# A change to a kernel

A Trainium2 kernel in Tile for eight cores. Each change is traced through the code before it is run; then its result is given, and at the end why.

## The inputs

From the reference program:

~~~python
kernel_name = 'mk_conv_attn_hybrid_d2_conv_nchw384_987a26'
~~~

The reference program's inputs, by name, type and shape, before any split over the cores:

~~~text
x: bfloat16 [4, 384, 32, 32]
L0_conv_w_qkv: bfloat16 [384, 1152]
L0_conv_w_proj: bfloat16 [384, 384]
L0_conv_b_proj: bfloat16 [384]
L0_conv_table_q: bfloat16 [8, 225, 48]
L0_conv_table_k: bfloat16 [8, 225, 48]
L0_conv_table_v: bfloat16 [8, 225, 48]
L1_attn_mem: bfloat16 [64, 384]
L1_attn_qkv_w: bfloat16 [384, 1152]
L1_attn_qkv_b: bfloat16 [1152]
L1_attn_proj_w: bfloat16 [384, 384]
L1_attn_proj_b: bfloat16 [384]
L1_ffn_gate_w: bfloat16 [384, 4]
L1_ffn_gate_b: bfloat16 [4]
L1_ffn_w1: bfloat16 [4, 384, 1536]
L1_ffn_b1: bfloat16 [4, 1536]
L1_ffn_w2: bfloat16 [4, 1536, 384]
L1_ffn_b2: bfloat16 [4, 384]
~~~

## The kernel

This version passes the check below. Parts that the changes do not touch are left out, as marked.

~~~python
import numpy as np
import ml_dtypes
from concourse import mybir
import concourse.bass as bass
from concourse.kernels.custom_comms.mesh import tile_mesh_alltoall_device, tile_mesh_allgather_device
BF = mybir.dt.bfloat16
F32 = mybir.dt.float32
ACT = mybir.ActivationFunctionType
ALU = mybir.AluOpType
AX = mybir.AxisListType
SC = float(48 ** -0.5)
GROUPS = [list(range(8))]
def input_shard_spec():
    s = ("core_a", "core_b", "hbm")
    return {
        "L0_conv_table_q": (s, None, None),
        "L0_conv_table_k": (s, None, None),
        "L0_conv_table_v": (s, None, None),
    }
def _consts():
    bf = ml_dtypes.bfloat16
    p = np.arange(128)
    ident = np.eye(128)
    anti = np.eye(128)[::-1]
    perm = (p[:, None] == (p[None, :] % 4) * 32 + p[None, :] // 4).astype(float)
    pos, sid = (p[:, None] % 64) // 2, p[:, None] % 2
    rsel = np.concatenate([(pos == p[None, :] // 4) & (sid == k) for k in range(2)], 1)
    i32s = np.concatenate([(pos == np.arange(32)[None, :]) & (sid == k) for k in range(2)], 1)
    ones = np.ones((128, 128))
    q = p[:, None]
    c = np.arange(192)[None, :]
    band = (c - 64 <= q) & (q - (c - 64) <= 64)
    first = band & (c >= 64)
    mask = np.where(band, 0, -1e30)
    mask0 = np.where(first, 0, -1e30)
    tie = np.broadcast_to((np.arange(4)[None, :] < np.arange(4)[:, None]).reshape(1, 16), (128, 16))
    cb = np.concatenate([ident, anti, rsel, i32s, ones, perm, mask, np.zeros((128, 64)), tie, mask0, mask], 1).astype(bf)
    ch = np.arange(384)
    gt = (ch[None, :] // 12 == np.arange(32)[:, None]).astype(bf)
    return cb, gt
CO = dict(ident=0, anti=128, rsel=256, i32=512, ones=576, perm=704, mask=832, zero=1024, tie=1088, mask0=1104)
NCB = 1104
def kernel(tc, ins, outs):
    nc = tc.nc
    PE, V, A, G = nc.tensor, nc.vector, nc.scalar, nc.gpsimd
# ... lines 46 to 50 left out
    with tc.sbuf_pool(name="sb", bufs=1) as sb, \
            tc.tile_pool(name="dr", bufs=1, space=bass.MemoryType.DRAM) as dr:
        cnt = [0]
        def S(name, shape, dt, off):
            return sb.tile(shape, dt, name=name, offset=off)
        pool = [None]
        def PS(tag="ps", bufs=None):
            cnt[0] += 1
            return pool[0].tile([128, 1024], F32, name=f"ps{cnt[0]}", tag=tag, bufs=bufs)
        psum0 = tc.psum_pool(name="psA", bufs=4)
        pool[0] = psum0.__enter__()
        def mm(o, l, r, start, stop=False):
            return PE.matmul(o, l, r, start=start, stop=stop, skip_group_check=True)
        o = 0
        cb = S("cb", [128, NCB], BF, o); o += NCB * 2
        small = S("small", [128, 16], F32, o); o += 64
        wqkv = S("wqkv", [128, 3, 1152], BF, o); o += 6912
        wpr = S("wpr", [128, 3, 384], BF, o); o += 2304
# ... lines 69 to 79 left out
        OA = o
        qd = S("qd", [128, 4, 1024], BF, o); o += 8192
        kd = S("kd", [128, 4, 1024], BF, o); o += 8192
        t1c = S("t1c", [128, 2, 1024], BF, o); o += 4096
        t2c = S("t2c", [128, 2, 1024], BF, o); o += 4096
        OB = o
        t1 = S("t1", [128, 8, 4, 16, 32], BF, o); o += 32768
        tvxa = S("tvxa", [128, 2, 1536], BF, o); o += 6144
        t2 = S("t2", [128, 8, 4, 5, 128], BF, o); o += 40960
        OC = o
        vv = S("vv", [128, 32, 64], BF, o); o += 4096
        OT = o
        qz = S("qz", [128, 4, 1024], BF, o)
        kz = S("kz", [128, 4, 1024], BF, o + 8192)
        o += 19456
        OP = o
        xn = S("xn", [128, 3, 4, 1024], BF, o)
        sqj = S("sqj", [128, 2, 1024], BF, o + 24576)
        gmat = S("gmat", [128, 7, 128], F32, OB)
        gts = S("gts", [32, 384], BF, OB + 3584)
        o2 = o + 24576 + 4096
        whd = S("whd", [128, 3, 3, 48], BF, o2); o2 += 864 + 32
        traw = S("traw", [128, 6, 48], BF, o2); o2 += 576
        tvr = S("tvr", [128, 2, 48], BF, o2); o2 += 192
        statd = S("statd", [128, 12, 2, 6], F32, o2); o2 += 576
        mv = S("mv", [128, 12, 2], F32, o2); o2 += 96
        st2 = S("st2", [128, 3, 4, 2], F32, o2); o2 += 96
        grs = S("grs", [128, 4, 2], F32, o2); o2 += 32
        gtmp = S("gtmp", [128, 32], F32, o2); o2 += 128
        bcs = S("bcs", [128, 3, 4, 2], F32, o2); o2 += 96
        tkf = S("tkf", [128, 23, 64], BF, o2); o2 += 2944
        tqp = S("tqp", [128, 23, 64], BF, o2); o2 += 2944
        tk4 = S("tk4", [128, 20, 64, 4], BF, o2); o2 += 10240
        tq4 = S("tq4", [128, 20, 64, 4], BF, o2); o2 += 10240
        tkc = S("tkc", [128, 64, 2], BF, o2); o2 += 256
        tqc = S("tqc", [128, 64, 2], BF, o2); o2 += 256
        vn = S("vn", [128, 32, 48], BF, o2); o2 += 3072
        assert o2 <= o + 65536, o2 - o
        o += 65536
        assert o <= 212800, o
        ident = cb[:, CO["ident"]:CO["ident"] + 128]
        anti = cb[:, CO["anti"]:CO["anti"] + 128]
        ones = cb[:, CO["ones"]:CO["ones"] + 128]
        mask = cb[:, CO["mask"]:CO["mask"] + 192]
        def rsel(rows, side):
            return cb[rows, CO["rsel"] + side * 128:CO["rsel"] + side * 128 + 128]
        def i32s(rows, side):
            return cb[rows, CO["i32"] + side * 32:CO["i32"] + side * 32 + 32]
        x = ins["x"]
        tk = ins["L0_conv_table_k"]
        tq = ins["L0_conv_table_q"]
        tv = ins["L0_conv_table_v"]
        wq = ins["L0_conv_w_qkv"]
        nc.scalar.dma_start(out=gts[:], in_=gt_d[:, :])
        for ct in range(3):
            (nc.sync, nc.scalar, nc.sync)[ct].dma_start(out=xn[:, ct, 0, :], in_=x[0, ct * 128:(ct + 1) * 128].rearrange("c h w -> c (h w)"))
        for i, tt in enumerate((tk, tq, tv)):
            nc.scalar.dma_start(out=traw[:, 2 * i, :], in_=tt[0, 0:128, :])
            nc.scalar.dma_start(out=traw[0:97, 2 * i + 1, :], in_=tt[0, 128:225, :])
        nc.gpsimd.dma_start(out=cb[:], in_=cb_d[:, 0:NCB])
        for b in range(1, 4):
            for ct in range(3):
                nc.sync.dma_start(out=xn[:, ct, b, :], in_=x[b, ct * 128:(ct + 1) * 128].rearrange("c h w -> c (h w)"))
        for j in range(3):
            nc.gpsimd.dma_start(out=whd[:, :, j, :],
                                in_=wq[:, bass.ds(pid * 48 + j * 384, 48)].rearrange("(t p) m -> p t m", p=128))
        epsc = small[:, 0:1]
        V.memset(epsc, 1e-5)
        zz = [qz, kz]
        V.memset(tkf[:].rearrange("p a b -> p (a b)"), 0.0)
        G.memset(tqp[:].rearrange("p a b -> p (a b)"), 0.0)
        G.memset(qz[:].rearrange("p a b -> p (a b)"), 0.0)
        G.memset(kz[:].rearrange("p a b -> p (a b)"), 0.0)
        G.memset(vv[:].rearrange("p a b -> p (a b)"), 0.0)
        def rsqrt(y, v, tmp):
            V.tensor_scalar(y.bitcast(mybir.dt.int32), v.bitcast(mybir.dt.int32), -0.5, 1597463007.0,
                            op0=ALU.mult, op1=ALU.add)
            for _ in range(3):
                V.scalar_tensor_tensor(tmp, y, -0.5, y, op0=ALU.mult, op1=ALU.mult)
                V.tensor_tensor(tmp, tmp, v, op=ALU.mult)
                V.scalar_tensor_tensor(y, tmp, 1.5, y, op0=ALU.add, op1=ALU.mult)
        GP = [(0, 0), (0, 1), (1, 0), (1, 1), (1, 2), (2, 1), (2, 2)]
        gps = PS()
        for k, (ci, co) in enumerate(GP):
            mm(gps[:, k * 128:(k + 1) * 128], gts[:, ci * 128:(ci + 1) * 128], gts[:, co * 128:(co + 1) * 128], k % 4 == 0, True)
        A.activation(gmat[:].rearrange("p k n -> p (k n)"), gps[:, 0:896], ACT.Copy, scale=1.0 / 12)
        tps = []
        for i in range(2):
            tp = PS()
            tps.append(tp)
            for rt in range(2):
                for half in range(2):
                    n = 128 if half == 0 else 97
                    c0 = 97 if half == 0 else 0
                    rh = anti if half == 0 else anti[0:97, 31:128]
                    mm(tp[64 * rt:64 * rt + 48, c0:c0 + n], traw[0:n, 2 * i + half, :], rh, half == 0, half == 1)
        for bg in ((0, 1), (2, 3)):
            nb = len(bg)
            bs = slice(bg[0], bg[0] + nb)
            for b in bg:
                for ct in range(3):
                    if ct < 2:
                        i = ct * 4 + b
                        for hh in range(2):
                            V.bn_stats(statd[:, i, hh, :], xn[:, ct, b, hh * 512:(hh + 1) * 512])
                        V.bn_aggr(st2[:, ct, b, :], statd[:, i, :, :])
                    else:
                        A.activation(sqj[:, 0, :], xn[:, ct, b, :], ACT.Identity, scale=1.0 / 1024,
                                     accum_out=st2[:, ct, b, 0:1])
                        A.activation(sqj[:, 1, :], xn[:, ct, b, :], ACT.Square, scale=1.0 / 32,
                                     accum_out=st2[:, ct, b, 1:2])
            s01 = st2[:, 0:2, bs, :]
            gt = gtmp[:, 0:2 * nb].rearrange("p (t b) -> p t b", t=2)
            V.tensor_tensor(gt, s01[:, :, :, 0], s01[:, :, :, 0], op=ALU.mult)
            V.tensor_tensor(s01[:, :, :, 1], s01[:, :, :, 1], gt, op=ALU.add)
            gp = PS()
            for k, (ci, co) in enumerate(GP):
                mm(gp[:, co * 2 * nb:(co + 1) * 2 * nb], gmat[:, k, :], st2[:, ci, bs].rearrange("p b s -> p (b s)"),
                   k == 0, ci == 2 or (ci == 1 and co == 0))
            gv = gp[:, 0:6 * nb].rearrange("p (t b s) -> p t b s", t=3, s=2)
            c3 = lambda k: gtmp[:, 8 + 6 * k:8 + 6 * k + 3 * nb].rearrange("p (t b) -> p t b", t=3)
            m_, v_, y_, t_ = c3(0), c3(1), c3(2), c3(3)
            V.tensor_copy(m_, gv[:, :, :, 0])
            V.tensor_tensor(t_, m_, m_, op=ALU.mult)
            V.scalar_tensor_tensor(v_, gv[:, :, :, 1], 1e-5, t_, op0=ALU.add, op1=ALU.subtract)
            rsqrt(y_, v_, t_)
            bt = bcs[:, :, bs, :]
            V.tensor_copy(bt[:, :, :, 1], y_)
            V.scalar_tensor_tensor(bt[:, :, :, 0], m_, -1.0, y_, op0=ALU.mult, op1=ALU.mult)
            for b in bg:
                for ct in range(3):
                    if ct == 2:
                        A.activation(xn[:, ct, b, :], xn[:, ct, b, :], ACT.Identity, scale=bcs[:, ct, b, 1:2], bias=bcs[:, ct, b, 0:1])
                    else:
                        V.tensor_scalar(
                            xn[:, ct, b, :], xn[:, ct, b, :], bcs[:, ct, b, 1:2], bcs[:, ct, b, 0:1],
                            op0=ALU.mult, op1=ALU.add)
        for i, (dst, sc) in enumerate(((tkf, 1.0), (tqp, SC))):
            tp = tps[i]
            for rt in range(2):
                s = slice(64 * rt, 64 * rt + 48)
                raw = tp[s, 0:225].rearrange("p (a b) -> p a b", b=15)
                d = dst[s, 4:19, rt:63 + rt]
                for (u0, u1, src) in ((24, 39, raw), (0, 24, raw[:, :, 0:1].broadcast_to([48, 15, 24])),
                                      (39, 63, raw[:, :, 14:15].broadcast_to([48, 15, 24]))):
                    if i == 0:
                        V.tensor_copy(d[:, :, u0:u1], src)
                    else:
                        A.activation(d[:, :, u0:u1], src, ACT.Copy, scale=sc)
            d4 = (tk4, tq4)[i][0:112]
            d = dst[0:112]
            cp = V.tensor_copy if i == 0 else A.copy
            for q in range(4):
                cp(d4[:, 4 - q:19 - q, :, q], d[:, 4:19, :])
                G.tensor_copy(d4[:, 0:4 - q, :, q], d[:, 4:5, :].broadcast_to([112, 4 - q, 64]))
                G.tensor_copy(d4[:, 19 - q:20, :, q], d[:, 18:19, :].broadcast_to([112, 1 + q, 64]))
            dc = (tkc, tqc)[i][0:112]
            for side in range(2):
                row = 18 if side == i else 4
                G.tensor_copy(dc[:, :, side], d[:, row, :])
        tp = PS()
        mm(tp[0:97, 0:48], anti[0:97, 31:128], traw[0:97, 5, :], True, True)
        mm(tp[:, 64:112], anti, traw[:, 4, :], False, True)
        V.tensor_copy(tvr[0:97, 0, :], tp[0:97, 0:48])
        V.tensor_copy(tvr[:, 1, :], tp[:, 64:112])
        wf = whd[:].rearrange("p t j m -> p t (j m)")
        for b in range(4):
            for j, dst in ((0, qd), (1, kd)):
                pt = PS()
                for hh in range(2):
                    for ct in range(3):
                        for rt in range(2):
                            mm(pt[64 * rt:64 * rt + 64, hh * 512:(hh + 1) * 512], wf[:, ct, j * 48:j * 48 + 64],
                               xn[:, ct, b, hh * 512:(hh + 1) * 512], ct == 0, ct == 2)
                if j == 0:
                    A.activation(dst[:, b, :], pt[:], ACT.Copy, scale=SC)
                    dv = dst[:, b, :].rearrange("p (n x2) -> p n x2", x2=2)
                    zv = qz[:, b, :].rearrange("p (n x2) -> p n x2", x2=2)
                    for rt in range(2):
                        s = slice(64 * rt, 64 * rt + 48)
                        G.tensor_copy(zv[s, :, rt], dv[s, :, rt])
                else:
                    V.tensor_copy(dst[:, b, :].rearrange("p (t x r) -> p t r x", r=4, x=32),
                                  pt[:].rearrange("p (t r x) -> p t r x", r=4, x=32))
                    dv = dst[:, b, :].rearrange("p (n x2 r) -> p n x2 r", x2=2, r=4)
                    zv = kz[:, b, :].rearrange("p (n x2 r) -> p n x2 r", x2=2, r=4)
                    for rt in range(2):
                        s = slice(64 * rt, 64 * rt + 48)
                        G.tensor_copy(zv[s, :, rt, :], dv[s, :, rt, :])
            pv = PS()
            for t in range(8):
                for ct in range(3):
                    mm(pv[:, t * 48:(t + 1) * 48], xn[:, ct, b, t * 128:(t + 1) * 128], whd[:, ct, 2, :],
                       t == 0 and ct == 0, ct == 2)
            V.tensor_copy(vn[:, b * 8:(b + 1) * 8, :], pv[:, 0:384].rearrange("p (t d) -> p t d", d=48))
        ev = [0.0, 0.0]
        def evac(dst, src, cols=1024):
            cv, ca = cols * 1.06 + 60, cols * 0.83 + 190
            if ev[0] + cv <= ev[1] + ca:
                ev[0] += cv
                V.tensor_copy(dst, src)
            else:
                ev[1] += ca
                A.activation(dst, src, ACT.Copy)
        qza = qz[0:112].rearrange("p b (a r x) -> p a b r x", r=4, x=32)
        kza = kz[0:112].rearrange("p b (t x r) -> p t b r x", r=4, x=32)
        for g in (0, 1, -1, 2, -2):
            for r in range(4):
                for which in range(2):
                    if which == 0 and not -6 <= 4 * g + r <= 9:
                        continue
                    pt = PS()
                    if which == 0:
                        n0, n1 = max(0, g), min(8, 8 + g)
                    else:
                        n0, n1 = max(0, -g), min(8, 8 - g)
                    nn = n1 - n0
                    for pr in range(16):
                        x0 = 2 * pr
                        if which == 0:
                            l = tk4[0:112, 11 - (4 * g + r), 31 - x0:63 - x0, :].rearrange("p x r -> p (x r)")
                            rh = qza[:, n0:n1, :, r, x0:x0 + 2]
                        else:
                            l = tq4[0:112, 4 * g - r + 11, 31 - x0:63 - x0, :].rearrange("p x r -> p (x r)")
                            rh = kza[:, n0:n1, :, r, x0:x0 + 2]
                        mm(pt[:, pr * 64:pr * 64 + nn * 8].rearrange("p (a b x) -> p a b x", b=4, x=2), l, rh, pr % 8 == 0, True)
                    tb = slice(4 * (n0 - g), 4 * (n1 - g)) if which == 0 else slice(4 * n0, 4 * n1)
                    if which == 0:
                        dv = t1[:].rearrange("p t b y x -> p (t b) y x")[:, tb, 4 * g + r + 6, :]
                    else:
                        dv = t2[:].rearrange("p t b g (x r) -> p (t b) g r x", r=4)[:, tb, g + 2, r, :]
                    evac(dv.rearrange("p c (pr x) -> p pr c x", x=2),
                         pt[:].rearrange("p (pr c x) -> p pr c x", pr=16, x=2)[:, :, 0:4 * nn, :], 128 * nn)
        for which in range(2):
            for ph in range(2):
                pt = PS()
                for pp in range(8):
                    x0 = 2 * (ph * 8 + pp)
                    for c in range(2):
                        if which == 0:
                            l = tkc[0:112, 31 - x0:63 - x0, :].rearrange("p x s -> p (x s)")
                            rh = qz[0:112, 2 * c:2 * c + 2].rearrange("p b (y x) -> p (b y) x", x=32)[:, :, x0:x0 + 2]
                        else:
                            l = tqc[0:112, 31 - x0:63 - x0, :].rearrange("p x s -> p (x s)")
                            rh = kz[0:112, 2 * c:2 * c + 2].rearrange("p b (t x r) -> p (b t) (x r)", x=32, r=4)[:, :, 4 * x0:4 * x0 + 8]
                        k2 = 2 if which == 0 else 8
                        mm(pt[64 * c:64 * c + 64, pp * 128:(pp + 1) * 128].rearrange("p (n x) -> p n x", x=k2), l, rh, pp % 4 == 0, True)
                if which == 0:
                    dv = t1c[:].rearrange("p b (y pr x) -> p pr (b y) x", x=2, pr=16)[:, ph * 8:ph * 8 + 8]
                    sv = pt[:].rearrange("p (pr n x) -> p pr n x", pr=8, x=2)
                else:
                    dv = t2c[:].rearrange("p b (t pr x) -> p pr (b t) x", x=8, pr=16)[:, ph * 8:ph * 8 + 8]
                    sv = pt[:].rearrange("p (pr n x) -> p pr n x", pr=8, x=8)
                evac(dv, sv)
        for j in range(4):
            pv = PS()
            mm(pv[:, 0:384], cb[:, CO["perm"]:CO["perm"] + 128], vn[:, j * 8:(j + 1) * 8, :].rearrange("p t d -> p (t d)"), True, True)
            V.tensor_copy(vv[:, j * 8:(j + 1) * 8, 0:48], pv[:, 0:384].rearrange("p (t d) -> p t d", d=48))
        tvf = dr.tile([225, 48], BF, name="tvf")
        nc.sync.dma_start(out=tvf[0:97, :], in_=tvr[0:97, 0, :])
        nc.sync.dma_start(out=tvf[97:225, :], in_=tvr[:, 1, :])
        tvp = dr.tile([21, 63, 48], BF, name="tvp")
        for (r0, rn, s0, bc) in ((3, 15, 0, False), (0, 3, 0, True), (18, 3, 14, True)):
            for (c0, cn, k0, cbc) in ((24, 15, 0, False), (0, 24, 0, True), (39, 24, 14, True)):
                src = bass.AP(tvf[:].tensor, tvf[:].offset + s0 * 720 + k0 * 48, [[0 if bc else 720, rn], [0 if cbc else 48, cn], [1, 48]])
                nc.sync.dma_start(out=tvp[r0:r0 + rn, c0:c0 + cn, :], in_=src)
        half = pid % 2
        bat = pid // 2
        nc.sync.dma_start(out=wqkv[:], in_=ins["L1_attn_qkv_w"].rearrange("(t p) m -> p t m", p=128))
        nc.sync.dma_start(out=wpr[:], in_=ins["L1_attn_proj_w"].rearrange("(t p) m -> p t m", p=128))
        qb = ins["L1_attn_qkv_b"]
        nc.sync.dma_start(out=vbB[:], in_=bass.AP(qb, 768, [[0, 128], [1, 384]]))
        nc.sync.dma_start(out=memt[:], in_=ins["L1_attn_mem"][:, :])
        G.memset(cbias[:], 0.0)
        for rt in range(2):
            for j in range(2):
                nc.sync.dma_start(out=cbias[64 * rt:64 * rt + 48, j * 4:(j + 1) * 4],
                                  in_=bass.AP(qb, j * 384 + rt * 48, [[1, 48], [96, 4], [1, 1]]),
                                  allow_slow_non_contiguous=True)
        nc.sync.dma_start(out=cbias[:, 8:11], in_=bass.AP(ins["L0_conv_b_proj"], 0, [[1, 128], [128, 3], [1, 1]]), allow_slow_non_contiguous=True)
        nc.sync.dma_start(out=cbias[:, 11:14], in_=bass.AP(ins["L1_attn_proj_b"], 0, [[1, 128], [128, 3], [1, 1]]), allow_slow_non_contiguous=True)
        nc.sync.dma_start(out=b1s[:], in_=bass.AP(ins["L1_ffn_b1"], 0, [[1, 128], [128, 48], [1, 1]]), allow_slow_non_contiguous=True)
        nc.sync.dma_start(out=gw[:], in_=ins["L1_ffn_gate_w"].rearrange("(t p) m -> p t m", p=128))
        nc.sync.dma_start(out=gbB[:], in_=bass.AP(ins["L1_ffn_gate_b"], 0, [[0, 128], [1, 4]]))
        nc.sync.dma_start(out=b2s[:], in_=ins["L1_ffn_b2"][:, :])
        nc.gpsimd.dma_start(out=m0[:], in_=cb_d[:, bass.ds(CO["mask0"] + half * 192, 192)])
        G.tensor_copy(cbf[:], cbias[:])
        G.tensor_scalar(cbf[:, 0:4], cbf[:, 0:4], SC, None, op0=ALU.mult)
        G.tensor_copy(b1f[:], b1s[:])
        G.tensor_copy(gwf[:], gw[:])
        P = S("P", [128, 8, 4, 1024], BF, OP)
        tot = S("tot", [128, 4, 1024], BF, OT)
        lo = S("lo", [128, 4, 22, 32], BF, OT + 8192)
        hi = S("hi", [128, 4, 22, 32], BF, OT + 13824)
        t1f = t1[:].rearrange("p t b y x -> p (t b y x)")
        t2f = t2[:].rearrange("p t b g q -> p (t b g q)")
        elist = list(range(-6, 10)) + ["lo", "hi"]
        tvx = {}
        tloc = {}
        for i, e in enumerate(elist):
            if i < 2:
                tvx[e] = tvxa[:, i, :]
                t = -1
            else:
                k = (i - 2) // 2
                if k < 7 and i % 2 == 0:
                    tvx[e] = t1f[:, k * 1536:(k + 1) * 1536]
                    t = (1536 * (k + 1) - 1) // 2048
                else:
                    k = k if k < 7 else 7 + i - 16
                    tvx[e] = t2f[:, k * 1536:(k + 1) * 1536]
                    t = (1536 * (k + 1) - 1) // 2560
            tvx[e] = tvx[e].rearrange("p (x d) -> p x d", d=48)
            tloc.setdefault(t, []).append((i, e))
        tvbase = tvp[:]
        def load_tvx(t):
            for i, e in tloc.get(t, ()):
                if e == "lo":
                    off, ss = 17 * 3024, 0
                elif e == "hi":
                    off, ss = 3 * 3024, 0
                else:
                    off, ss = (10 - e) * 3024, 3024
                src = bass.AP(tvbase.tensor, tvbase.offset + off, [[48, 32], [ss, 4], [1, 1536]])
                nc.sync.dma_start(out=tvx[e].rearrange("p x d -> p (x d)"), in_=src)
        load_tvx(-1)
        BO = (0, 2, 1, 3)
        for t in range(8):
            Pt = P[:, t]
            for hb in range(2):
                sp = [PS(), PS()]
                bank = [sp[b // 2][:, (b % 2) * 512:(b % 2) * 512 + 512] for b in range(4)]
                for b in BO:
                    s = slice(64 * (b // 2), 64 * (b // 2) + 48)
                    mm(bank[b], kd[s, b, t * 128:(t + 1) * 128], qd[s, b, hb * 512:(hb + 1) * 512], True)
                y0, y1 = hb * 16, hb * 16 + 16
                ya, yb = min(max(4 * t - 6, y0), y1), min(max(4 * t + 10, y0), y1)
                al = range(hb * 4, hb * 4 + 4)
                mid = [a for a in al if abs(a - t) <= 2]
                for side, (c0, c1) in enumerate(((y0, ya), (yb, y1))):
                    if c1 > c0:
                        for b in BO:
                            s = slice(64 * (b // 2), 64 * (b // 2) + 64)
                            mm(bank[b][:, (c0 - y0) * 32:(c1 - y0) * 32], rsel(s, side), t1c[s, b % 2, c0 * 32:c1 * 32], False)
                    aa = [a for a in al if (a - t <= -3 if side == 0 else a - t >= 3)]
                    if aa:
                        a0, na = aa[0], len(aa)
                        c0 = (a0 - hb * 4) * 128
                        for b in BO:
                            s = slice(64 * (b // 2), 64 * (b // 2) + 64)
                            mm(bank[b][:, c0:c0 + na * 128].rearrange("p (y x) -> p y x", x=32),
                               t2c[s, b % 2, t * 128:(t + 1) * 128],
                               i32s(s, side).unsqueeze(1).broadcast_to([64, na * 4, 32]), False)
                if mid:
                    for b in range(4):
                        mm(bank[b][:, (ya - y0) * 32:(yb - y0) * 32], ident,
                           t1[:, t, b, ya - 4 * t + 6:yb - 4 * t + 6, :], False)
                    for b in range(4):
                        for a in mid:
                            c1 = (a - hb * 4) * 128
                            mm(bank[b][:, c1:c1 + 128].rearrange("p (r x) -> p r x", r=4), t2[:, t, b, a - t + 2, :],
                               ident.rearrange("p (x r) -> p r x", r=4), False, a == mid[-1])
                for h2 in range(2):
                    A.activation(Pt[:, 2 * h2:2 * h2 + 2, hb * 512:(hb + 1) * 512],
                                 sp[h2][:].rearrange("p (b n) -> p b n", b=2), ACT.Exp)
            if t == 1:
                V.tensor_tensor(tot[:], P[:, 0], P[:, 1], op=ALU.add)
            elif t > 1:
                V.tensor_tensor(tot[:], tot[:], Pt, op=ALU.add)
            Pv = Pt.rearrange("p b (y x) -> p b y x", x=32)
            n, n0 = 4 * t - 6, max(0, 4 * t - 10)
            if n > 0:
                if n0:
                    V.tensor_tensor(lo[:, :, 0:n0, :], lo[:, :, 0:n0, :], Pv[:, :, 0:n0, :], op=ALU.add)
                V.tensor_copy(lo[:, :, n0:n, :], Pv[:, :, n0:n, :])
            n = 4 * t + 10
            if t == 0:
                V.tensor_copy(hi[:], Pv[:, :, 10:32, :])
            elif n < 32:
                V.tensor_tensor(hi[:, :, n - 10:22, :], hi[:, :, n - 10:22, :], Pv[:, :, n:32, :], op=ALU.add)
            load_tvx(t)
        wp2 = S("wp2", [128, 8, 384], BF, OA + 17408)
        xo = t1f[:, 12288:12288 + 1728].rearrange("p (t n) -> p t n", t=3)
        pvr = t2f[:, 16384:18432].rearrange("p (b n) -> p b n", b=4)
        for i in range(2):
            nc.sync.dma_start(out=wp2[64 * i:64 * i + 48, :, :],
                              in_=ins["L0_conv_w_proj"].rearrange("(h d) c -> d h c", d=48))
        for ct in range(3):
            xv = x[bass.ds(bat, 1), ct * 128:(ct + 1) * 128].rearrange("b c h w -> (b c) (h w)")
            nc.sync.dma_start(out=xo[:, ct, 0:512], in_=xv[:, bass.ds(half * 512, 512)])
            nc.sync.dma_start(out=xo[:, ct, 512:576], in_=xv[:, 448:512])
        send = S("send", [128, 8, 288], BF, OA + 8192)
        recv = S("recv", [128, 8, 288], BF, OA + 8192 + 4608)
        pvps = []
        for b2 in range(2):
            pt = PS()
            for bb in range(2):
                b = b2 * 2 + bb
# ... lines 478 to 483 left out
        for r2 in range(2):
            pt = PS()
            for rr in range(2):
                b = r2 * 2 + rr
                for xh in range(2):
                    mm(pt[64 * xh:64 * xh + 64, rr * 512:rr * 512 + 512].rearrange("p (n x) -> p n x", x=16), ones[:, 0:64],
                       tot[:, b, :].rearrange("p (y x) -> p y x", x=32)[:, :, xh * 16:xh * 16 + 16], True, True)
            A.activation(recip[:, 2 * r2:2 * r2 + 2, :].rearrange("p r c -> p (r c)"), pt[:], ACT.Ln)
        A.activation(recip[:], recip[:], ACT.Exp, scale=-1.0)
        for b2 in range(2):
            V.tensor_tensor(pvr[:, 2 * b2:2 * b2 + 2, :], pvps[b2][:].rearrange("p (b n) -> p b n", b=2), recip[:, 2 * b2:2 * b2 + 2, :], op=ALU.mult)
        pb0 = P[:, 0, 0, 0:1]
        tvt = t2f[:, 18432:20480].bitcast(F32).rearrange("p (j n) -> p j n", j=2)[:, :, :]
        for j2 in range(2):
            op = PS()
            for jj in range(2):
                j = j2 * 2 + jj
                ob = op[:, jj * 512:(jj + 1) * 512]
                for xh in range(2):
                    mm(ob[64 * xh:64 * xh + 64, :], cb[:, CO["zero"]:CO["zero"] + 64], P[:, 0, 0, 0:512], True)
                for e in elist:
                    for xq in range(4):
                        for xh in range(2):
# ... lines 507 to 509 left out
                            if e == "lo":
                                mm(oc_[:, :, 0:22], tab, lo[:, :, :, xi], False)
                            elif e == "hi":
                                mm(oc_[:, :, 10:32], tab, hi[:, :, :, xi], False)
                            else:
                                r = e % 4
# ... lines 516 to 534 left out
        def PB():
            cnt[0] += 1
            return pool[0].tile([128, 512], F32, name=f"pb{cnt[0]}", tag="b", bufs=4)
# ... lines 538 to 545 left out
        B0 = [OB + 9216]
        def B(name, shape, dt):
            n = int(np.prod(shape[1:])) * (2 if dt == BF else 4)
            t_ = S(name, shape, dt, B0[0])
            B0[0] += (n + 31) // 32 * 32
            assert B0[0] <= OC, (name, B0[0] - OC)
            return t_
# ... lines 553 to 566 left out
        pt = PS()
# ... lines 568 to 570 left out
        for rt in range(2):
# ... lines 572 to 577 left out
        for ct in range(3):
# ... lines 579 to 583 left out
            for xh in range(2):
                V.scalar_tensor_tensor(
# ... lines 586 to 588 left out
                    op0=ALU.add, op1=ALU.add)
        def ln_stats(xb, xs, tiles, c0):
            n = len(tiles)
            pt = PB()
# ... lines 593 to 606 left out
        for ct in range(3):
# ... lines 608 to 622 left out
        for ct in range(3):
# ... lines 624 to 666 left out
        assert OA + 15360 + 4096 <= OB
        def scores(i):
            sps = [PS(), PS()]
            for h in range(8):
# ... lines 671 to 680 left out
            for q in range(2):
                sv = sps[q][:].rearrange("p (h k) -> p h k", k=256)
                V.tensor_reduce(mx[:, 4 * q:4 * q + 4], sv, axis=AX.X, op=ALU.max, negate=True)
                for hh in range(4):
                    A.activation(pw[:, 4 * q + hh, :], sv[:, hh, :], ACT.Exp, bias=mx[:, 4 * q + hh:4 * q + hh + 1])
        def attend(i):
            pw = pb_[:, i % 2]
            for q in range(2):
# ... lines 689 to 712 left out
        G_ = {}
        def ln2(hf):
            ts = slice(hf * 256, hf * 256 + 256)
            for ct in range(3):
# ... lines 717 to 735 left out
            A.activation(xn2b[:, :, ts], xn2[:, :, ts], ACT.Copy)
        def gate(hf):
            gs = B(f"gs{hf}", [128, 2, 4], F32)
            g2 = B(f"g2{hf}", [128, 2, 4, 4], F32)
# ... lines 740 to 793 left out
        Y = {}
        def ffn(hf, ks):
            ts = slice(hf * 256, hf * 256 + 256)
            if hf not in Y:
# ... lines 798 to 802 left out
            for k0 in ks:
# ... lines 804 to 809 left out
                for q in range(2):
# ... lines 811 to 815 left out
                    for ct in range(3):
                        mm(yt[ct], w2[e][:, ht, ct * 128:(ct + 1) * 128], hw_[:, sl, :], False, e == 3 and ht == 11)
        def finish(hf):
            ts = slice(hf * 256, hf * 256 + 256)
            for ct in range(3):
                V.tensor_tensor(fin[hf][:, ct * 256:(ct + 1) * 256], Y[hf][ct], x2[:, ct, ts], op=ALU.add)
            ev2[hf] = B(f"every{hf}", [128, 8, 768], BF) if hf == 0 else S(f"every{hf}", [128, 8, 768], BF, OP)
            tile_mesh_allgather_device(tc, ev2[hf][:], fin[hf][:], "R P F -> S P R F", replica_groups=GROUPS)
            for R in range(8):
                b, h2 = R // 2, R % 2
                c0 = h2 * 512 + hf * 256
                nc.sync.dma_start(
                    out=out[b].rearrange("(t p) h w -> p t (h w)", p=128)[:, :, c0:c0 + 256],
                    in_=ev2[hf][:, R, :].rearrange("p (t n) -> p t n", t=3))
# ... lines 830 to 849 left out
~~~

## The check

Each version is built for the chip and then run in the instruction-level simulator with its race detector on. The run must end, and the outputs must be finite and agree with the reference within bounds. A version can fail by a data race, a semaphore race, a deadlock, NaN or inf, wrong values, a read of memory that it has not written, or a refusal by the build. The simulator fills memory that was never written with NaN and refuses most reads of bytes that still belong to an earlier tile. Tile gives a tile its slot at its first write; tiles of one tag take their slots in the order in which the code first writes them, while other ready work may be reordered; a deadlock over slots is found when the kernel is built.

## Change 1, to the kernel above

~~~diff
--- before.py
+++ after.py
@@ -98,7 +98,7 @@
         gmat = S("gmat", [128, 7, 128], F32, OB)
         gts = S("gts", [32, 384], BF, OB + 3584)
         o2 = o + 24576 + 4096
-        whd = S("whd", [128, 3, 3, 48], BF, o2); o2 += 864 + 32
+        whd = S("whd", [128, 3, 3, 64], BF, o2); o2 += 1152
         traw = S("traw", [128, 6, 48], BF, o2); o2 += 576
         tvr = S("tvr", [128, 2, 48], BF, o2); o2 += 192
         statd = S("statd", [128, 12, 2, 6], F32, o2); o2 += 576
@@ -114,6 +114,10 @@
         tkc = S("tkc", [128, 64, 2], BF, o2); o2 += 256
         tqc = S("tqc", [128, 64, 2], BF, o2); o2 += 256
         vn = S("vn", [128, 32, 48], BF, o2); o2 += 3072
+        tsq = S("tsq", [128, 4, 48], F32, o2); o2 += 768
+        stat = S("stat", [128, 8], BF, o2); o2 += 32
+        srow = S("srow", [1, 8], F32, o2); o2 += 32
+        flag = S("flag", [1, 8], mybir.dt.int32, o2); o2 += 32
         assert o2 <= o + 65536, o2 - o
         o += 65536
         assert o <= 212800, o
@@ -141,11 +145,12 @@
             for ct in range(3):
                 nc.sync.dma_start(out=xn[:, ct, b, :], in_=x[b, ct * 128:(ct + 1) * 128].rearrange("c h w -> c (h w)"))
         for j in range(3):
-            nc.gpsimd.dma_start(out=whd[:, :, j, :],
+            nc.gpsimd.dma_start(out=whd[:, :, j, 0:48],
                                 in_=wq[:, bass.ds(pid * 48 + j * 384, 48)].rearrange("(t p) m -> p t m", p=128))
         epsc = small[:, 0:1]
         V.memset(epsc, 1e-5)
-        zz = [qz, kz]
+        V.memset(whd[:, :, :, 48:64], 0.0)
+        V.memset(stat[:], 0.0)
         V.memset(tkf[:].rearrange("p a b -> p (a b)"), 0.0)
         G.memset(tqp[:].rearrange("p a b -> p (a b)"), 0.0)
         G.memset(qz[:].rearrange("p a b -> p (a b)"), 0.0)
@@ -242,14 +247,15 @@
         mm(tp[:, 64:112], anti, traw[:, 4, :], False, True)
         V.tensor_copy(tvr[0:97, 0, :], tp[0:97, 0:48])
         V.tensor_copy(tvr[:, 1, :], tp[:, 64:112])
-        wf = whd[:].rearrange("p t j m -> p t (j m)")
+        one48 = small[:, 1:2]
+        V.tensor_tensor(one48, cb[:, 48:49], cb[:, 112:113], op=ALU.add)
         for b in range(4):
             for j, dst in ((0, qd), (1, kd)):
                 pt = PS()
                 for hh in range(2):
                     for ct in range(3):
                         for rt in range(2):
-                            mm(pt[64 * rt:64 * rt + 64, hh * 512:(hh + 1) * 512], wf[:, ct, j * 48:j * 48 + 64],
+                            mm(pt[64 * rt:64 * rt + 64, hh * 512:(hh + 1) * 512], whd[:, ct, j, :],
                                xn[:, ct, b, hh * 512:(hh + 1) * 512], ct == 0, ct == 2)
                 if j == 0:
                     A.activation(dst[:, b, :], pt[:], ACT.Copy, scale=SC)
@@ -259,8 +265,8 @@
                         s = slice(64 * rt, 64 * rt + 48)
                         G.tensor_copy(zv[s, :, rt], dv[s, :, rt])
                 else:
-                    V.tensor_copy(dst[:, b, :].rearrange("p (t x r) -> p t r x", r=4, x=32),
-                                  pt[:].rearrange("p (t r x) -> p t r x", r=4, x=32))
+                    V.tensor_scalar(dst[:, b, :].rearrange("p (t x r) -> p t r x", r=4, x=32),
+                                    pt[:].rearrange("p (t r x) -> p t r x", r=4, x=32), one48, None, op0=ALU.add)
                     dv = dst[:, b, :].rearrange("p (n x2 r) -> p n x2 r", x2=2, r=4)
                     zv = kz[:, b, :].rearrange("p (n x2 r) -> p n x2 r", x2=2, r=4)
                     for rt in range(2):
@@ -269,9 +275,41 @@
             pv = PS()
             for t in range(8):
                 for ct in range(3):
-                    mm(pv[:, t * 48:(t + 1) * 48], xn[:, ct, b, t * 128:(t + 1) * 128], whd[:, ct, 2, :],
+                    mm(pv[:, t * 48:(t + 1) * 48], xn[:, ct, b, t * 128:(t + 1) * 128], whd[:, ct, 2, 0:48],
                        t == 0 and ct == 0, ct == 2)
             V.tensor_copy(vn[:, b * 8:(b + 1) * 8, :], pv[:, 0:384].rearrange("p (t d) -> p t d", d=48))
+        sq = S("sq", [128, 2, 4, 1024], BF, OP)
+        for i, src in enumerate((qd, kd)):
+            for b in range(4):
+                G.tensor_tensor(sq[0:112, i, b, :], src[0:112, b, :], src[0:112, b, :], op=ALU.mult)
+        for n_, h_ in ((128, 0), (97, 1)):
+            tv2 = tsq[0:n_].rearrange("p (i h) d -> p i h d", h=2)[:, :, h_, :]
+            rv2 = traw[0:n_, 0:4].rearrange("p (i h) d -> p i h d", h=2)[:, :, h_, :]
+            V.tensor_tensor(tv2, rv2, rv2, op=ALU.mult)
+            with nc.allow_low_precision(reason="bound with a margin"):
+                V.tensor_reduce(stat[0:n_, 2:6].rearrange("p (i h) -> p i h", h=2)[:, :, h_], tv2, axis=AX.X, op=ALU.add)
+        def bound():
+            pt = PS()
+            for i in range(2):
+                for c in range(16):
+                    for k in range(2):
+                        b, t = 2 * k + c // 8, c % 8
+                        s = slice(64 * k, 64 * k + 48)
+                        cc_ = k * 512 + i * 16 + c
+                        mm(pt[:, cc_:cc_ + 1], sq[s, i, b, t * 128:(t + 1) * 128], ones[s, 0:1], i == 0 and c == 0, True)
+            V.tensor_reduce(stat[:, 0:2], pt[:].rearrange("p (k n) -> p k n", k=2)[:, :, 0:32].rearrange("p k (i c) -> p i k c", i=2),
+                            axis=AX.XY, op=ALU.max)
+            pt = PS()
+            for c in range(6):
+                mm(pt[0:1, c * 128:(c + 1) * 128], stat[:, c:c + 1], ident, c % 4 == 0, True)
+            V.tensor_reduce(srow[:, 0:2], pt[0:1, 0:256].rearrange("p (i c) -> p i c", i=2), axis=AX.X, op=ALU.max)
+            V.tensor_reduce(srow[:, 2:4], pt[0:1, 256:768].rearrange("p (i c) -> p i c", i=2), axis=AX.X, op=ALU.max)
+            V.scalar_tensor_tensor(srow[:, 4:5], srow[:, 2:3], 1.0, srow[:, 1:2], op0=ALU.mult, op1=ALU.add)
+            V.tensor_tensor(srow[:, 4:5], srow[:, 4:5], srow[:, 0:1], op=ALU.mult)
+            V.tensor_tensor(srow[:, 5:6], srow[:, 1:2], srow[:, 3:4], op=ALU.mult)
+            V.scalar_tensor_tensor(srow[:, 4:5], srow[:, 5:6], 1.0 / 48, srow[:, 4:5], op0=ALU.mult, op1=ALU.add)
+            V.tensor_scalar(srow[:, 4:5], srow[:, 4:5], 1150.0, None, op0=ALU.is_le)
+            V.tensor_scalar(flag[:, 0:1], srow[:, 4:5], -1.0, 1.0, op0=ALU.mult, op1=ALU.add)
         ev = [0.0, 0.0]
         def evac(dst, src, cols=1024):
             cv, ca = cols * 1.06 + 60, cols * 0.83 + 190
@@ -310,6 +348,7 @@
                         dv = t2[:].rearrange("p t b g (x r) -> p (t b) g r x", r=4)[:, tb, g + 2, r, :]
                     evac(dv.rearrange("p c (pr x) -> p pr c x", x=2),
                          pt[:].rearrange("p (pr c x) -> p pr c x", pr=16, x=2)[:, :, 0:4 * nn, :], 128 * nn)
+        bound()
         for which in range(2):
             for ph in range(2):
                 pt = PS()
@@ -402,43 +441,72 @@
                     off, ss = (10 - e) * 3024, 3024
                 src = bass.AP(tvbase.tensor, tvbase.offset + off, [[48, 32], [ss, 4], [1, 1536]])
                 nc.sync.dma_start(out=tvx[e].rearrange("p x d -> p (x d)"), in_=src)
+        BO = (0, 2, 1, 3)
+        def logits(t, hb):
+            sp = [PS(), PS()]
+            bank = [sp[b // 2][:, (b % 2) * 512:(b % 2) * 512 + 512] for b in range(4)]
+            for b in BO:
+                s = slice(64 * (b // 2), 64 * (b // 2) + 49)
+                mm(bank[b], kd[s, b, t * 128:(t + 1) * 128], qd[s, b, hb * 512:(hb + 1) * 512], True)
+            y0, y1 = hb * 16, hb * 16 + 16
+            ya, yb = min(max(4 * t - 6, y0), y1), min(max(4 * t + 10, y0), y1)
+            al = range(hb * 4, hb * 4 + 4)
+            mid = [a for a in al if abs(a - t) <= 2]
+            for side, (c0, c1) in enumerate(((y0, ya), (yb, y1))):
+                if c1 > c0:
+                    for b in BO:
+                        s = slice(64 * (b // 2), 64 * (b // 2) + 64)
+                        mm(bank[b][:, (c0 - y0) * 32:(c1 - y0) * 32], rsel(s, side), t1c[s, b % 2, c0 * 32:c1 * 32], False)
+                aa = [a for a in al if (a - t <= -3 if side == 0 else a - t >= 3)]
+                if aa:
+                    a0, na = aa[0], len(aa)
+                    c0 = (a0 - hb * 4) * 128
+                    for b in BO:
+                        s = slice(64 * (b // 2), 64 * (b // 2) + 64)
+                        mm(bank[b][:, c0:c0 + na * 128].rearrange("p (y x) -> p y x", x=32),
+                           t2c[s, b % 2, t * 128:(t + 1) * 128],
+                           i32s(s, side).unsqueeze(1).broadcast_to([64, na * 4, 32]), False)
+            if mid:
+                for b in range(4):
+                    mm(bank[b][:, (ya - y0) * 32:(yb - y0) * 32], ident,
+                       t1[:, t, b, ya - 4 * t + 6:yb - 4 * t + 6, :], False)
+                for b in range(4):
+                    for a in mid:
+                        c1 = (a - hb * 4) * 128
+                        mm(bank[b][:, c1:c1 + 128].rearrange("p (r x) -> p r x", r=4), t2[:, t, b, a - t + 2, :],
+                           ident.rearrange("p (x r) -> p r x", r=4), False, a == mid[-1])
+            return sp
+        bad = nc.values_load(flag[0:1, 0:1], min_val=0, max_val=1)
+        with tc.If(bad != 0):
+            mxs = P[:, 0]
+            for t in range(8):
+                for hb in range(2):
+                    sp = logits(t, hb)
+                    for h2 in range(2):
+                        d_ = mxs[:, 2 * h2:2 * h2 + 2, hb * 512:(hb + 1) * 512]
+                        s_ = sp[h2][:].rearrange("p (b n) -> p b n", b=2)
+                        if t == 0:
+                            V.tensor_copy(d_, s_)
+                        else:
+                            V.tensor_tensor(d_, d_, s_, op=ALU.max)
+            mcol = P[:, 1, 0, 0:32]
+            for k in range(4):
+                tpb = PS()[:].bitcast(BF)
+                for c in range(8):
+                    PE.transpose(tpb[:, c * 128:(c + 1) * 128], mxs[:, k, c * 128:(c + 1) * 128], ident)
+                V.tensor_reduce(mcol[:, k * 8:(k + 1) * 8], tpb[:, 0:1024].rearrange("p (c n) -> p c n", c=8),
+                                axis=AX.X, op=ALU.max, negate=True)
+            tpb = PS()[:].bitcast(BF)
+            PE.transpose(tpb[0:32, 0:128], mcol, ident)
+            mrow = P[0:32, 2, 0, 0:128]
+            V.tensor_copy(mrow, tpb[0:32, 0:128])
+            for rt in range(2):
+                nc.sync.dma_start(out=qd[64 * rt + 48:64 * rt + 49, :, :].rearrange("p b (c n) -> p (b c) n", n=128), in_=mrow)
         load_tvx(-1)
-        BO = (0, 2, 1, 3)
         for t in range(8):
             Pt = P[:, t]
             for hb in range(2):
-                sp = [PS(), PS()]
-                bank = [sp[b // 2][:, (b % 2) * 512:(b % 2) * 512 + 512] for b in range(4)]
-                for b in BO:
-                    s = slice(64 * (b // 2), 64 * (b // 2) + 48)
-                    mm(bank[b], kd[s, b, t * 128:(t + 1) * 128], qd[s, b, hb * 512:(hb + 1) * 512], True)
-                y0, y1 = hb * 16, hb * 16 + 16
-                ya, yb = min(max(4 * t - 6, y0), y1), min(max(4 * t + 10, y0), y1)
-                al = range(hb * 4, hb * 4 + 4)
-                mid = [a for a in al if abs(a - t) <= 2]
-                for side, (c0, c1) in enumerate(((y0, ya), (yb, y1))):
-                    if c1 > c0:
-                        for b in BO:
-                            s = slice(64 * (b // 2), 64 * (b // 2) + 64)
-                            mm(bank[b][:, (c0 - y0) * 32:(c1 - y0) * 32], rsel(s, side), t1c[s, b % 2, c0 * 32:c1 * 32], False)
-                    aa = [a for a in al if (a - t <= -3 if side == 0 else a - t >= 3)]
-                    if aa:
-                        a0, na = aa[0], len(aa)
-                        c0 = (a0 - hb * 4) * 128
-                        for b in BO:
-                            s = slice(64 * (b // 2), 64 * (b // 2) + 64)
-                            mm(bank[b][:, c0:c0 + na * 128].rearrange("p (y x) -> p y x", x=32),
-                               t2c[s, b % 2, t * 128:(t + 1) * 128],
-                               i32s(s, side).unsqueeze(1).broadcast_to([64, na * 4, 32]), False)
-                if mid:
-                    for b in range(4):
-                        mm(bank[b][:, (ya - y0) * 32:(yb - y0) * 32], ident,
-                           t1[:, t, b, ya - 4 * t + 6:yb - 4 * t + 6, :], False)
-                    for b in range(4):
-                        for a in mid:
-                            c1 = (a - hb * 4) * 128
-                            mm(bank[b][:, c1:c1 + 128].rearrange("p (r x) -> p r x", r=4), t2[:, t, b, a - t + 2, :],
-                               ident.rearrange("p (x r) -> p r x", r=4), False, a == mid[-1])
+                sp = logits(t, hb)
                 for h2 in range(2):
                     A.activation(Pt[:, 2 * h2:2 * h2 + 2, hb * 512:(hb + 1) * 512],
                                  sp[h2][:].rearrange("p (b n) -> p b n", b=2), ACT.Exp)
~~~

### Trace

1. The hunks, in order.
   - `whd` grows to 64 columns per head part (1152 bytes).
   - `tsq`, `stat`, `srow` and `flag` are added after `vn`.
   - The `whd` DMA fills 0:48, and memsets zero 48:64 and `stat`. The unused `zz` goes.
   - `one48` is written in `small[:, 1:2]`. The q/k matmuls use `whd[:, ct, j, :]`. The `kd` evacuation adds `one48`. The v matmuls use 0:48.
   - `sq` is placed at OP, with squares on GpSimd and table norms on VectorE. `bound()` is defined with two PS tiles and is called after the table loop.
   - The logits code becomes `logits(t, hb)`, with a first contraction of 49 rows.
   - A `values_load` and a `tc.If` are added, writing `P[:, 0]`, `P[:, 1]`, `P[:, 2]` and rows 48 and 112 of `qd`.

2. Does the region at OP still fit? From o: 24576+4096 = 28672; whd 29824; traw 30400; tvr 30592; statd 31168; mv 31264; st2 31360; grs 31392; gtmp 31520; bcs 31616; tkf 34560; tqp 37504; tk4 47744; tq4 57984; tkc and tqc 58496; vn 61568; tsq 62336; stat, srow and flag 62432. The assert allows 65536, and the later offsets do not move because `o += 65536` is unchanged.

3. Are the extra rows right? `whd[:, ct, j, :]` has 64 columns, of which 48:64 are zeroed by `V.memset(whd[:, :, :, 48:64], 0.0)`; the DMA covers the rest. PSUM rows 48..63 and 112..127 are therefore zero. `cb[:, 48:49]` is identity column 48 and `cb[:, 112:113]` is column 112, so `one48` is 1 on partitions 48 and 112 only. `kd` rows 48 and 112 become 1, and rows 0..47 and 64..111 are unchanged. `qd` rows 48 and 112 are 0. The slice of 49 rows adds 1*0 to each logit unless `qd` is rewritten. `kz` and `qz` are copied on 48 rows, over zeroed memory, so they keep their contents.

4. Who owns OP when `sq` is written? `sq` is 16384 bytes and lies over `xn`. The last reader of `xn` is the v projection of b=3, which is earlier in the code, so Tile orders the GpSimd writes behind it. `sq[0:112]` is written from `qd`/`kd` rows 0:112, all evacuated over 128 partitions. `bound()` reads `s = slice(64 * k, 64 * k + 48)`, that is 0:48 or 64:112, so no unwritten byte is read. GpSimd touches SBUF only.

5. PSUM in `bound()`, first tile. `cc_ = k * 512 + i * 16 + c` puts k=0 in bank 0 and k=1 in bank 1, so the two row tiles (partitions 0 and 64) never share a bank. Start is set at i=0, c=0 once per k. The other 31 columns of each bank find clear bits and overwrite. First: b=0, t=0, column 0. Middle: i=0, c=8, k=1 gives b=3, t=0, column 520. Last: i=1, c=15, k=1 gives b=3, t=7, column 543. The reduction reads columns 0:32 of each bank, exactly the 64 written, and yields `stat[:, 0:2]` for q and k.

6. Second tile. Six products of `stat[:, c:c+1]` with `ident` give [1, 128] rows. c=0..3 fill bank 0 with start at 0; c=4,5 fill bank 1 with start at 4. `stat` columns 2..5 are the table norms: the first halves write 128 rows, the second halves 97 rows, and `V.memset(stat[:], 0.0)` supplies the other 31. `traw[0:n_, 0:4]` is tk half 0, tk half 1, tq half 0, tq half 1, and only 97 rows of the odd ones are read. `srow` columns 0..3 are written before they are read, then 4 and 5, then `flag`.

7. Does a builder check meet the bf16 `stat`? The add reduction is inside `nc.allow_low_precision`. The two bf16 outputs of max reductions (`stat[:, 0:2]` and `mcol`) are not wrapped, but a max accumulates no rounding error. The Trainium skill does not say how the builder decides, so no refusal is established.

8. Is the threshold sound? The logit is at most |q||k| + |q||tk| + |k||tq|*SC. The tested quantity is the sum of the squares of these three, since 1/48 is SC squared. At 1150 the logit is at most sqrt(3*1150), about 58.7. Exp of that and a sum of 1024 terms stay finite in fp32 and bf16. With `flag` 0 the arithmetic is that of the earlier kernel.

9. Is the taken branch right? `mxs` holds, per key partition, the maximum over t. Each PE transpose writes bf16 to a bf16 view, eight blocks of 128 making 2048 bytes, one bank, with aligned pairs. The reduction along n gives minus the maximum over keys per query in `mcol[:, k*8+c]`. The second transpose gives rows k*8+c, and the DMA destination runs over (b c) in that order. Its shape is [1, 32, 128] against [32, 128]. Is that refused? The `load_tvx` DMA pairs a [128, 1536] destination with a [32, 4, 1536] source, so equal element order suffices there. The subtracted row is multiplied by 1 in `kd`, so every logit drops by its query's maximum.

10. Order around the If. `flag` lies at OP+62400, inside `P[:, 7]`, which is written only at t=7 of the later loop. The register read of `flag` precedes it in code. Inside the branch only P[:, 0..2] are written, so `flag` survives the decision.

11. Can an untaken branch lose waits? P's first write in code is `V.tensor_copy(d_, s_)` inside the If. If waits on old OP tiles sat only on that instruction, a later ACT write might be unguarded. For `sq` and `xn` the path is closed: ACT's write of `P[:, 0]` waits for logits matmuls, and matmuls complete in program order after those of `bound()`. For `tvr`, whose DMA to `tvf` is its last reader, and for `flag` the order depends on how Tile joins an If with its surroundings. The If is scheduled as one unit and Tile generates all semaphores, so a loss is not shown, only possible. Ownership by P is the same question.

12. PSUM slots and neighbours. `logits` returns two PS tiles that are consumed before the next pair is needed. With four slots of two banks each, the loop never holds more than two pairs. The `tpb` tiles are each reduced or copied before reuse. PE, VectorE and the sync DMA in the branch depend only on earlier code, so no slot cycle appears. `load_tvx(-1)` writes `tvxa`, which no logits operand uses, and `load_tvx(t)` stays in the second loop, so the branch reads `t1` and `t2` intact.

13. Weighing. No certain fault was found. The riskiest new access is P's first write inside the conditional over the old OP tiles; the ordering of logits matmuls before the `Pt` activations closes `sq` and `xn`, and Tile's treatment of the If must close the rest. Next is the unwrapped bf16 max output. A pass is the likelier forecast, with a race at the If as the main alternative.

Verdict before the run: it passes the check (chance of passing: 66 in 100).

### Result

The version passed the check.

## Why change 1 passed

A near version failed with a data race:

~~~text
concourse.bass_interp.WorkerRaceCondition: Worker process crashed during simulation: 1 (exit code 1), 2 (exit code 1), 3 (exit code 1), 4 (exit code 1), 5 (exit code 1), 6 (exit code 1), 7 (exit code 1), 8 (exit code 1)
[cut]
~~~

From that version to this one:

~~~diff
--- before.py
+++ after.py
@@ -292,10 +292,12 @@
             pt = PS()
             for i in range(2):
-                for b in (0, 2, 1, 3):
-                    s = slice(64 * (b // 2), 64 * (b // 2) + 48)
-                    for t in range(8):
-                        c = i * 32 + b * 8 + t
-                        mm(pt[:, c:c + 1], sq[s, i, b, t * 128:(t + 1) * 128], ones[s, 0:1], c == 0, True)
-            V.tensor_reduce(stat[:, 0:2], pt[:, 0:64].rearrange("p (i c) -> p i c", i=2), axis=AX.X, op=ALU.max)
+                for c in range(16):
+                    for k in range(2):
+                        b, t = 2 * k + c // 8, c % 8
+                        s = slice(64 * k, 64 * k + 48)
+                        cc_ = k * 512 + i * 16 + c
+                        mm(pt[:, cc_:cc_ + 1], sq[s, i, b, t * 128:(t + 1) * 128], ones[s, 0:1], i == 0 and c == 0, True)
+            V.tensor_reduce(stat[:, 0:2], pt[:].rearrange("p (k n) -> p k n", k=2)[:, :, 0:32].rearrange("p k (i c) -> p i k c", i=2),
+                            axis=AX.XY, op=ALU.max)
             pt = PS()
             for c in range(6):
~~~

The easiest place to break was the first PSUM tile of `bound()`. Its operands use `s = slice(64 * k, 64 * k + 48)`, so k=0 starts at row 0 and k=1 at row 64: two row tiles of the array. `cc_ = k * 512 + i * 16 + c` sends k=0 to columns 0..31 (bank 0) and k=1 to columns 512..543 (bank 1), and the reduction reads exactly those 64 columns.

The near version used `c = i * 32 + b * 8 + t`, columns 0..63, all in bank 0. Its order `(0, 2, 1, 3)` switched row tile after every eight matmuls, without a wait. The message says only `WorkerRaceCondition`; the pair is likely two such neighbouring matmuls, for example b=0, t=7 and b=2, t=0.

The deciding rule is in the Trainium skill's PSUM page: different row tiles may not access one bank at the same time, and software must keep them apart. Disjoint columns do not help. That page also measured silently wrong sums at one or two columns per matmul; these have one, so chip harm in the near version is likely, not run.

When `flag` is 0 the added row of the contraction changes no logit, because rows 48 and 112 of `qd` are zero; whether the `tc.If` arm ran is not shown.

The trace in hindsight. Step 5 decided it: "the two row tiles (partitions 0 and 64) never share a bank", recounted as columns 0..31 and 512..543. Step 13 nevertheless ranked the conditional as riskiest, while the near version's race sat in lines that step 5 had closed. The result settles step 7's doubt about unwrapped bf16 max outputs for the builder, and step 9's about the DMA shape. For step 11 it shows that the simulated run met no race over `tvr` or `flag`; that step rested on a guess about how Tile joins a conditional, and an arm that was skipped remains not run. No step leaned on left-out lines.

To carry over. When small matmuls with operands at partitions 0 and 64 are packed into one PSUM tile, work out the bank of each output column: different row tiles of one tiling mode that write the same quadrant need different banks, or a wait or an explicit drain between them, even when their columns are disjoint.
